# A change to a kernel

A Trainium2 kernel in raw Bass. Each change is traced through the code before it is run; then its result is given, and at the end why.

## The inputs

From the reference program:

~~~python
kernel_name = 'mk_gnn_ffn_d1_gnn_r8_cb85c2'
~~~

The reference program's inputs, by name, type and shape:

~~~text
x: float32 [384, 1024]
src: int32 [6144]
dst: int32 [6144]
edge_type_5: int32 [6144]
L0_gnn_edge_type_weights: float32 [4]
L0_gnn_wq: float32 [1024, 1024]
L0_gnn_bq: float32 [1024]
L0_gnn_wk: float32 [1024, 1024]
L0_gnn_bk: float32 [1024]
L0_gnn_wv: float32 [1024, 1024]
L0_gnn_bv: float32 [1024]
L0_gnn_wiq: float32 [1024, 1024]
L0_gnn_biq: float32 [1024]
L0_gnn_wik: float32 [1024, 1024]
L0_gnn_bik: float32 [1024]
L0_gnn_wiv: float32 [1024, 1024]
L0_gnn_biv: float32 [1024]
L0_gnn_wo: float32 [1024, 1024]
L0_gnn_bo: float32 [1024]
L0_ffn_q_w: float32 [1024, 1024]
L0_ffn_k_w: float32 [1024, 1024]
L0_ffn_v_w: float32 [64, 1024, 128]
L0_ffn_o_w: float32 [64, 128, 1024]
L0_ffn_sel_v_w: float32 [64, 1024]
L0_ffn_sel_o_w: float32 [64, 1024]
L0_ffn_route_scale: float32 [1]
~~~

## The kernel

This version passes the check below. Parts that the changes do not touch are left out, as marked.

~~~python
import concourse.bass as bass
from concourse import mybir
from contextlib import ExitStack
P = 128
N = 384
NT = N // P
D = 1024
KT = D // P
HALF = D // 2
EDGES = 6144
CHUNKS = EDGES // P
GD = 64
PAIRS = D // P
FH = 8
FE = 8
GROUPS = 2 * FH
EPS = 1e-5
GNN_SCALE = 1.0 / 8.0
FFN_SCALE = float(P) ** -0.5
NO_EDGE = -(2.0 ** 120)
RING = 3
U_PAIR = 3 * PAIRS
U_WO = U_PAIR + 3 * PAIRS
U_ROUTER = U_WO + 8
U_HEAD = U_ROUTER + 1
HEAD_UNITS = 12
BODY_UNITS = 18
U_LOOP = U_HEAD + HEAD_UNITS
U_LAST = U_LOOP + (FH - 1) * BODY_UNITS - 2
UNITS = U_LAST + 8
assert UNITS % RING == 0 and U_ROUTER % RING == 2 and BODY_UNITS % RING == 0
LN_BANKS = (6, 7, 3, 4, 5, 0)
WO_BANKS = ((3, 4, 5), (0, 1, 2))
LN_STEPS = 2 * NT
RF = 2
GF = 7
QF, KF = 5, 0
VF = ((2, 3, 4), (0, 1, 2))
SF = (5, 6, 7)
TF = (0, 1, 2)
TF_FIRST = (3, 4, 6)
OF = ((3, 4, 5), (6, 7, 3))
OF_LAST = ((0, 1, 2), (5, 6, 7))
CF = 4
PIECE = CHUNKS // PAIRS
REPEATED = 2.0 ** 20
POOL_NO_EDGE, POOL_LAST = 3, 5 + FE
class Tally:
    def __init__(self, sem):
        self.sem, self.n, self.turns = sem, 0, 0
    def add(self, instruction):
        instruction.then_inc(self.sem, 1)
        self.n += 1
    def value(self):
        return self.turns + self.n
    def enter(self, turn, per_turn):
        self.start, self.per_turn = self.n, per_turn
        self.turns = turn * per_turn
    def leave(self, turns):
        assert self.n - self.start == self.per_turn, (self.n - self.start, self.per_turn)
        self.n, self.turns = self.start + self.per_turn * turns, 0
def gnn_switch_kernel(nc, x_in, units, biases, bo, edge_type_weights, route_scale, edge_cols, src_row, dst_row, out):
    fp32, f32r, bf16 = mybir.dt.float32, mybir.dt.float32r, mybir.dt.bfloat16
    fp16, int32 = mybir.dt.float16, mybir.dt.int32
    ALU, ACT, AX = mybir.AluOpType, mybir.ActivationFunctionType, mybir.AxisListType.X
    ctx = ExitStack()
    with ctx:
        def sb(name, shape, dt):
            return ctx.enter_context(nc.sbuf_tensor(name, shape, dt))
        def sem(name):
            return ctx.enter_context(nc.semaphore(name))
        w_raw = sb("w_raw", [P, RING, D], fp32)
        w_hi = sb("w_hi", [P, RING, D], f32r)
        w_lo = sb("w_lo", [P, RING, D], f32r)
        hT_hi, hT_lo = sb("hT_hi", [P, KT, N], f32r), sb("hT_lo", [P, KT, N], f32r)
        qT_hi, qT_lo = sb("qT_hi", [P, KT, N], f32r), sb("qT_lo", [P, KT, N], f32r)
        kT_hi, kT_lo = sb("kT_hi", [P, KT, N], f32r), sb("kT_lo", [P, KT, N], f32r)
        vT_hi, vT_lo = sb("vT_hi", [P, KT, N], f32r), sb("vT_lo", [P, KT, N], f32r)
        oT_hi, oT_lo = hT_hi, hT_lo
        gc_hi, gc_lo = qT_hi, qT_lo
        q2_hi, q2_lo = sb("q2_hi", [P, N], f32r), sb("q2_lo", [P, N], f32r)
        k2_hi, k2_lo = sb("k2_hi", [P, N], f32r), sb("k2_lo", [P, N], f32r)
        v2_hi, v2_lo = sb("v2_hi", [P, NT, 2 * P], f32r), sb("v2_lo", [P, NT, 2 * P], f32r)
        pT_hi, pT_lo = sb("pT_hi", [P, 2, NT, N], f32r), sb("pT_lo", [P, 2, NT, N], f32r)
        x = sb("x", [P, NT, D], fp32)
        mask8 = sb("mask8", [P, NT, N], fp32)
        gates = mask8[:, 0, :].rearrange("p (t g) -> p t g", t=NT)
        scratch = sb("scratch", [P, 6144], fp32)
        normed = scratch[:, 3072:6144].rearrange("p (t d) -> p t d", t=NT)
        rows = scratch[:, 0:2 * PIECE * P].bitcast(int32).rearrange("p (a n) -> p a n", a=2)
        keys = scratch[:, 1536:1536 + PIECE * P]
        no_edge = scratch[:, 2304:2304 + N]
        same = scratch[:, 3072:3072 + PIECE * (PIECE + 1) * P // 4].bitcast(bf16)
        later = scratch[:, 4608:4608 + PIECE * P]
        kind = scratch[:, 5376:5376 + CHUNKS]
        picked = scratch[:, 5424:5424 + 4 * CHUNKS].rearrange("p (k c) -> p k c", k=4)
        S = scratch[:, 0:6 * N].rearrange("p (t n) -> p t n", t=6)
        v2T = scratch[:, 5760:5760 + N]
        route = scratch[:, 0:3072].rearrange("p (a g e) -> p a g e", a=8, e=FE)
        gate_rows = scratch[:, 0:3072].rearrange("p (e n) -> p e n", e=FE)
        F = scratch[:, 3072:3072 + NT * N].rearrange("p (t n) -> p t n", t=NT)
        gated = scratch[:, 4224:4224 + 2 * N].rearrange("p (b n) -> p b n", b=2)
        context = scratch[:, 4992:4992 + N]
        v_sum = scratch[:, 5376:5376 + N].rearrange("p (t d) -> p t d", t=NT)
        gateT = scratch[0:FH * FE, 5760:5760 + N]
        ident = sb("ident", [P, P], fp32)
        desc = sb("desc", [P, FE], fp32)
        diagonal = sb("diagonal", [P, NT], int32)
        bias = sb("bias", [P, 6, KT], fp32)
        edge = sb("edge", [P, 3, CHUNKS], int32)
        key = sb("key", [P, CHUNKS], fp32)
        dup = sb("dup", [P, CHUNKS], fp32)
        cell = sb("cell", [P, CHUNKS], int32)
        code = sb("code", [P, CHUNKS], int32)
        weight = sb("weight", [P, CHUNKS], fp32)
        etw = sb("etw", [P, 4], fp32)
        etw_abs = sb("etw_abs", [P, 4], fp32)
        w8 = sb("w8", [P, 4], fp32)
        rs = sb("rs", [P, 1], fp32)
        stats = sb("stats", [P, NT, 2, 6], fp32)
        moments = sb("moments", [P, NT, 2], fp32)
# ... lines 122 to 131 left out
        holds = sb("holds", [P, 6], fp32)
        best = sb("best", [P, 6, 3 * GROUPS], fp32)
        v_gate = sb("v_gate", [P, NT, FE], fp32)
        bank = [ctx.enter_context(nc.psum_tensor(f"bank{i}", [P, 512], fp32)) for i in range(8)]
        gate_rows_dram = nc.dram_tensor("gate_rows_scratch", (FH * FE, N), fp32).ap()
        mask_dram = nc.dram_tensor("mask_scratch", (N * N, 1), fp32).ap()
        raw_landed = [sem(f"raw_landed{s}") for s in range(RING)]
        hi_ready, unit_used = sem("hi_ready"), sem("unit_used")
        lo_ready = [sem(f"lo_ready{s}") for s in range(RING)]
        x0_landed = sem("x0_landed")
        x_landed = [sem(f"x_landed{t}") for t in range(NT)]
        consts_landed, bo_landed = sem("consts_landed"), sem("bo_landed")
        pool_consts, pool_step, dve_consts = sem("pool_consts"), sem("pool_step"), sem("dve_consts")
        var_ready, rstd_ready, normed_ready = sem("var_ready"), sem("rstd_ready"), sem("normed_ready")
        normed_T, hT_hi_done, hT_lo_done = sem("normed_T"), sem("hT_hi_done"), sem("hT_lo_done")
        tile_done, act_warm, last_normed = sem("tile_done"), sem("act_warm"), sem("last_normed")
        qkv_hi_done, qkv_lo_done = sem("qkv_hi_done"), sem("qkv_lo_done")
        rows_landed, keys_made = sem("rows_landed"), sem("keys_made")
        no_edge_landed, weights_ready, cells_ready = sem("no_edge_landed"), sem("weights_ready"), sem("cells_ready")
        diagonal_landed, edges_landed, mask_landed = sem("diagonal_landed"), sem("edges_landed"), sem("mask_landed")
        etw_abs_ready, etw_exp, etw_exp1, etw_log = (sem("etw_abs_ready"), sem("etw_exp"), sem("etw_exp1"),
                                                     sem("etw_log"))
        v2_cleared, dve_step = sem("v2_cleared"), sem("dve_step")
        q2_hi_done, q2_lo_done, k2_hi_done, k2_lo_done = (sem("q2_hi_done"), sem("q2_lo_done"), sem("k2_hi_done"),
                                                          sem("k2_lo_done"))
        v2T_ready, v2_back, v2_hi_done, v2_lo_done = (sem("v2T_ready"), sem("v2_back"), sem("v2_hi_done"),
# ... lines 158 to 180 left out
        def _(sp):
            def load_x(t):
                sp.dma_start(x[:, t, :], x_tiles[:, t, :]).then_inc(x_landed[t], 16)
            def load_first(s):
                sp.dma_start(w_raw[:, s, :], units[s]).then_inc(raw_landed[s], 16)
            for f in range(2):
                cols = slice(f * HALF, (f + 1) * HALF)
                sp.dma_start(x[:, 0, cols], x_tiles[:, 0, cols]).then_inc((x0_landed, x_landed[0])[f], 16)
            load_x(1)
            load_x(2)
            load_first(0)
            load_first(1)
            sp.dma_start(rows[:, 0, :], src_row[0].partition_broadcast(P)).then_inc(rows_landed, 16)
            sp.dma_start(rows[:, 1, :], dst_row[0].partition_broadcast(P)).then_inc(rows_landed, 16)
            load_first(2)
            sp.dma_start(bo_row, bo.partition_broadcast(P)).then_inc(bo_landed, 16)
            sp.wait_ge(pool_consts, POOL_NO_EDGE)
            sp.dma_start(mask_dram.rearrange("(t p n) k -> p t (n k)", t=NT, p=P),
                         no_edge.unsqueeze(1).to_broadcast([P, NT, N])).then_inc(no_edge_landed, 16)
            with sp.Fori(1, UNITS // RING) as turn:
                for s in range(RING):
                    sp.wait_ge(lo_ready[s], turn)
                    sp.dma_start(w_raw[:, s, :], units[turn * RING + s]).then_inc(raw_landed[s], 16)
            for f in range(2):
                for t in range(NT):
                    sp.wait_ge(out_added, 6 * FH + NT * f + t + 1)
                    sp.dma_start(out_tiles[:, t, f * HALF:(f + 1) * HALF],
                                 x[:, t, f * HALF:(f + 1) * HALF]).then_inc(out_stored, 16)
            sp.wait_ge(out_stored, 16 * 2 * NT)
        @block.gpsimd
        def _(pool):
            pool.memset(minus_half[:], -0.5).then_inc(pool_consts, 1)
            pool.memset(ident[:], 0.0).then_inc(pool_step, 1)
            pool.wait_ge(pool_step, 1)
            pool.affine_select(out=ident[:], in_=ident[:], compare_op=ALU.not_equal, fill=1.0, base=0,
                               pattern=[[-1, P]], channel_multiplier=1).then_inc(pool_consts, 1)
            def rstds_of(turn):
                for t in range(NT):
                    n = turn * NT + t + 1
                    pool.wait_ge(var_ready, n)
                    pool.tensor_tensor(rstd[:, t:t + 1], var_eps[:, t:t + 1], minus_half[:],
                                       ALU.pow).then_inc(pool_step, 1)
                    pool.wait_ge(pool_step, 1 + turn + n)
                    pool.tensor_tensor(shift[:, t:t + 1], neg_mean[:, t:t + 1], rstd[:, t:t + 1],
                                       ALU.mult).then_inc(rstd_ready, 1)
            def make_lo(u, s):
                pool.wait_ge(hi_ready, u + 1)
                pool.tensor_tensor(w_lo[:, s, :], w_raw[:, s, :], w_hi[:, s, :].bitcast(fp32),
                                   ALU.subtract).then_inc(lo_ready[s], 1)
            def scatter(cells, values, landed):
                pool.indirect_dma_start(out=mask_dram, out_offset=bass.IndirectOffsetOnAxis(ap=cells, axis=0),
                                        in_=values, in_offset=None, bounds_check=N * N - 1,
                                        oob_is_err=False).then_inc(landed, 16)
            pool.memset(no_edge, NO_EDGE).then_inc(pool_consts, 1)
            pool.iota(diagonal[:], pattern=[[P, NT]], base=0, channel_multiplier=1).then_inc(pool_consts, 1)
            for e in range(FE):
                pool.memset(desc[:, e:e + 1], float(FE - e)).then_inc(pool_consts, 1)
            pool.wait_ge(pool_consts, 1)
            rstds_of(0)
            pool.wait_ge(hT_hi_done, LN_STEPS)
            pool.memset(later, 1.0).then_inc(pool_step, 1)
            pool.wait_ge(pool_step, 1 + NT + 1)
            pool.affine_select(out=later, in_=later, compare_op=ALU.is_gt, fill=0.0, base=0,
                               pattern=[[1, PIECE * P]], channel_multiplier=-1).then_inc(pool_consts, 1)
            make_lo(0, 0)
            make_lo(2, 2)
            pool.wait_ge(weights_ready, 1)
            pool.wait_ge(no_edge_landed, 16)
            for t in range(NT):
                scatter(diagonal[:, t:t + 1], w8[:, 3:4], diagonal_landed)
            for j in range(PAIRS):
                u = 3 * j + 3
                make_lo(u, 0)
                pool.wait_ge(cells_ready, j + 1)
                if j == 0:
                    pool.wait_ge(diagonal_landed, 16 * NT)
                else:
                    pool.wait_ge(edges_landed, 16 * PIECE * j)
                for c in range(j * PIECE, (j + 1) * PIECE):
                    if c == j * PIECE + PIECE // 2:
                        make_lo(u + 2, 2)
                    scatter(cell[:, c:c + 1], weight[:, c:c + 1], edges_landed)
            pool.memset(v2_hi[:].bitcast(fp32), 0.0).then_inc(v2_cleared, 1)
            pool.memset(v2_lo[:].bitcast(fp32), 0.0).then_inc(v2_cleared, 1)
            with pool.Fori(U_PAIR // RING + 1, U_HEAD // RING) as turn:
                for s in range(RING):
                    make_lo(turn * RING + s, s)
            rstds_of(1)
            with pool.Fori(U_HEAD // RING, UNITS // RING) as turn:
                for s in range(RING):
                    make_lo(turn * RING + s, s)
        @block.scalar
        def _(act):
            act.wait_ge(pool_consts, 1)
            act.activation(warm[:], minus_half[:], ACT.Exp).then_inc(act_warm, 1)
            for dst, src in ((bias[:], biases), (edge[:], edge_cols),
                             (etw[:], edge_type_weights.partition_broadcast(P)),
                             (rs[:], route_scale.partition_broadcast(P))):
                act.dma_start(dst, src).then_inc(consts_landed, 16)
            def hi_at(base, step, per):
                first, turn = base
                u = first + step
                s = u % RING
                landed = 16 * (u // RING + 1)
                act.wait_ge(raw_landed[s], turn * (16 * per // RING) + landed)
                act.wait_ge(unit_used, turn * per + (u - (RING - 1)))
                act.activation(w_hi[:, s, :], w_raw[:, s, :], ACT.Copy).then_inc(hi_ready, 1)
            def hi_fixed(u, fresh=False):
                s = u % RING
                act.wait_ge(raw_landed[s], 16 * (u // RING + 1))
                if not fresh:
                    act.wait_ge(unit_used, u - (RING - 1))
                act.activation(w_hi[:, s, :], w_raw[:, s, :], ACT.Copy).then_inc(hi_ready, 1)
            def normalise(turn, t):
                act.wait_ge(rstd_ready, turn * NT + t + 1)
                act.activation(normed[:, t, :], x[:, t, :], ACT.Identity, scale=rstd[:, t:t + 1],
                               bias=shift[:, t:t + 1]).then_inc(normed_ready, 1)
            def hT_his(turn, t):
                for f in range(2):
                    n = 2 * t + f
                    act.wait_ge(normed_T, turn * LN_STEPS + n + 1)
                    act.activation(hT_hi[:, 4 * f:4 * f + 4, t * P:(t + 1) * P],
                                   bank[LN_BANKS[n]][:].rearrange("p (k n) -> p k n", k=4),
                                   ACT.Copy).then_inc(hT_hi_done, 1)
            def load_rows(piece_words):
                act.dma_start(rows[:, 0, :], src_row[piece_words].partition_broadcast(P)).then_inc(rows_landed, 16)
                act.dma_start(rows[:, 1, :], dst_row[piece_words].partition_broadcast(P)).then_inc(rows_landed, 16)
            normalise(0, 0)
            normalise(0, 1)
            hi_fixed(0, fresh=True)
            hT_his(0, 0)
            hT_his(0, 1)
            hT_his(0, 2)
            hi_fixed(1, fresh=True)
            hi_fixed(2, fresh=True)
            act.wait_ge(etw_abs_ready, 1)
            act.activation(w8[:], etw_abs[:], ACT.Exp, scale=-1.0).then_inc(etw_exp, 1)
            act.wait_ge(etw_exp1, 1)
            act.activation(etw_abs[:], w8[:], ACT.Ln).then_inc(etw_log, 1)
            with act.Fori(0, PAIRS) as j:
                for i, dst in enumerate((qT_hi, kT_hi, vT_hi)):
                    act.wait_ge(unit_used, j * 3 + i + 1)
                    act.activation(dst[:, j, :], bank[i][:, 0:N], ACT.Identity,
                                   bias=bias[:, i, bass.ds(j, 1)]).then_inc(qkv_hi_done, 1)
                    hi_at((0, j), i + 3, 3)
                act.wait_ge(keys_made, j + 1)
                load_rows(j + 1)
            def q2_hi_of(turn, b):
                act.wait_ge(unit_used, U_PAIR + 1 + turn * 3)
                act.activation(q2_hi[:], bank[6][:, 0:N], ACT.Identity, bias=b).then_inc(q2_hi_done, 1)
            def k2_hi_of(turn, b, at=6):
                act.wait_ge(unit_used, U_PAIR + 2 + turn * 3)
                act.activation(k2_hi[:], bank[at][:, 0:N], ACT.Identity, bias=b).then_inc(k2_hi_done, 1)
            def v2_hi_of(pair):
                act.wait_ge(v2_back, pair + 1)
                act.activation(v2_hi.rearrange("p t (a d) -> p t a d", a=2)[:, :, :, 0:GD],
                               bank[7][:, 0:N].rearrange("p (t a d) -> p t a d", t=NT, a=2),
                               ACT.Copy).then_inc(v2_hi_done, 1)
            def pT_hi_of(pair, head, group=None):
                banks = NT * (head if group is None else group)
                for m in range(NT):
                    act.wait_ge(probs_T, pair * 6 + NT * head + m + 1)
                    act.activation(pT_hi[:, head, m, :], bank[banks + m][:, 0:N], ACT.Copy).then_inc(pT_hi_done, 1)
            def exp_of(pair, head):
                act.wait_ge(max_ready, pair * 2 + head + 1)
                for t in range(NT):
                    c = NT * head + t
                    act.activation(S[:, c, :], S[:, c, :], ACT.Exp, bias=neg_mx[:, c:c + 1],
                                   accum_out=row_sum[:, c:c + 1]).then_inc(exp_done, 1)
            def oT_hi_of(pair, at):
                act.wait_ge(pair_out, pair + 1)
                act.activation(oT_hi[:, at, :], bank[7][:, 0:N], ACT.Copy).then_inc(oT_hi_done, 1)
# ... lines 353 to 356 left out
            act.wait_ge(bo_added, PAIRS)
            act.wait_ge(edges_landed, 16 * CHUNKS)
            act.dma_start(mask8[:], mask_dram.rearrange("(t p n) k -> p t (n k)", t=NT, p=P)).then_inc(mask_landed, 16)
            exp_of(0, 0)
            exp_of(0, 1)
# ... lines 362 to 390 left out
            act.activation(route[:, 0].rearrange("p g e -> p (g e)"), bank[RF][:, 0:N], ACT.Exp,
                           scale=-1.0).then_inc(router_exp, 1)
            def f_hi_of(dst, b, done, need):
                act.wait_ge(unit_used, need)
                act.activation(dst[:], bank[b][:, 0:N], ACT.Copy).then_inc(done, 1)
            def f_exp_of(head):
                for t in range(NT):
                    act.wait_ge(f_max, head * NT + t + 1)
                    act.activation(F[:, t, :], bank[SF[t]][:, 0:N], ACT.Exp, bias=neg_mx[:, t:t + 1],
                                   scale=FFN_SCALE, accum_out=row_sum[:, t:t + 1]).then_inc(f_exp, 1)
            def fv_hi_of(head):
                act.wait_ge(v_gated, head * 6 + 6)
                act.activation(v2_hi[:, :, 0:P], v_sum, ACT.Copy).then_inc(fv_hi_done, 1)
            def f_pT_hi_of(head, banks=TF):
                for m in range(NT):
                    act.wait_ge(f_probs_T, head * NT + m + 1)
                    act.activation(pT_hi[:, 0, m, :], bank[banks[m]][:, 0:N], ACT.Copy).then_inc(f_pT_hi, 1)
            def context_of(head):
                act.wait_ge(f_context, head + 1)
                act.activation(context, bank[CF][:, 0:N], ACT.Copy).then_inc(context_ready, 1)
            def gc_hi_of(head, e):
                act.wait_ge(gated_ready, head * FE + e + 1)
                act.activation(gc_hi[:, e, :], gated[:, e % 2, :], ACT.Copy).then_inc(gc_hi_done, 1)
            def load_gate_rows(head):
                act.dma_start(gate_rows,
                              gate_rows_dram[bass.ds(head * FE, FE), :].partition_broadcast(P)).then_inc(rows_ready, 16)
            hi_fixed(U_HEAD + 2)
            hi_fixed(U_HEAD + 3)
# ... lines 419 to 441 left out
                def his(first, end):
                    for i in range(first, end):
                        hi_at(base, i, BODY_UNITS)
# ... lines 445 to 483 left out
        def _(dve):
            step = Tally(dve_step)
            def settled():
                dve.wait_ge(step.sem, step.value())
            def layer_stats(t, f):
                step.add(dve.bn_stats(stats[:, t, f, :], x[:, t, f * HALF:(f + 1) * HALF]))
            def layer_moments(t):
                settled()
                step.add(dve.bn_aggr(moments[:, t, :], stats[:, t].rearrange("p f s -> p (f s)")))
                settled()
                step.add(dve.tensor_scalar(neg_mean[:, t:t + 1], moments[:, t, 0:1], -1.0, None, ALU.mult))
                dve.tensor_scalar(var_eps[:, t:t + 1], moments[:, t, 1:2], EPS, None, ALU.add).then_inc(var_ready, 1)
            def hT_los(turn, t):
                for f in range(2):
                    n = 2 * t + f
                    dve.wait_ge(hT_hi_done, turn * LN_STEPS + n + 1)
                    to = (slice(None), slice(4 * f, 4 * f + 4), slice(t * P, (t + 1) * P))
                    dve.tensor_tensor(hT_lo[to], bank[LN_BANKS[n]][:].rearrange("p (k n) -> p k n", k=4),
                                      hT_hi[to].bitcast(fp32), ALU.subtract).then_inc(hT_lo_done, 1)
            dve.wait_ge(x0_landed, 16)
            layer_stats(0, 0)
            for t in range(NT):
                dve.wait_ge(x_landed[t], 16)
                for f in range(0 if t else 1, 2):
                    layer_stats(t, f)
                layer_moments(t)
            dve.wait_ge(consts_landed, 16 * 4)
            dve.scalar_tensor_tensor(etw_abs[:], etw[:], -1.0, etw[:], ALU.mult, ALU.max).then_inc(etw_abs_ready, 1)
            dve.wait_ge(rstd_ready, NT)
            dve.tensor_scalar(normed[:, NT - 1, :], x[:, NT - 1, :], moments[:, NT - 1, 0:1], rstd[:, NT - 1:NT],
                              ALU.subtract, ALU.mult).then_inc(last_normed, 1)
            for t in range(NT):
                hT_los(0, t)
            def make_lo(turn):
                dve.wait_ge(hi_ready, turn * RING + 2)
                dve.tensor_tensor(w_lo[:, 1, :], w_raw[:, 1, :], w_hi[:, 1, :].bitcast(fp32),
                                  ALU.subtract).then_inc(lo_ready[1], 1)
            make_lo(0)
            dve.wait_ge(pool_consts, POOL_LAST)
            step.add(dve.tensor_copy(key[:], edge[:, 1, :]))
            step.add(dve.tensor_scalar(diagonal[:], diagonal[:], float(N + 1), None, ALU.mult))
            step.add(dve.tensor_scalar(code[:], edge[:, 2, :], 3.0, None, ALU.add))
            settled()
            step.add(dve.scalar_tensor_tensor(key[:], edge[:, 0, :], float(N), key[:], ALU.mult, ALU.add))
            step.add(dve.tensor_scalar(code[:], code[:], 3, None, ALU.bitwise_and))
            settled()
            step.add(dve.tensor_copy(kind, code[:]))
            dve.wait_ge(etw_exp, 1)
            dve.tensor_scalar(w8[:], w8[:], 1.0, None, ALU.add).then_inc(etw_exp1, 1)
            dve.wait_ge(bo_landed, 16)
            def qkv_lo_of(j, i, dst, hi):
                dve.wait_ge(qkv_hi_done, j * 3 + i + 1)
                dve.scalar_tensor_tensor(dst[:, j, :], bank[i][:, 0:N], bias[:, i, bass.ds(j, 1)],
                                         hi[:, j, :].bitcast(fp32), ALU.add, ALU.subtract).then_inc(qkv_lo_done, 1)
            def key_row(j):
                dve.wait_ge(rows_landed, j * 32 + 32)
                dve.scalar_tensor_tensor(keys, rows[:, 0, :], float(N), rows[:, 1, :], ALU.mult,
                                         ALU.add).then_inc(keys_made, 1)
            def repeats(j, first, end):
                dve.wait_ge(keys_made, j + 1)
                for c in range(first, end):
                    at, wide = j * PIECE + c, (PIECE - c) * P
                    start = wide * (PIECE - c - 1) // 2
                    step.add(dve.scalar_tensor_tensor(same[:, start:start + wide], keys[:, c * P:PIECE * P],
                                                      key[:, bass.ds(at, 1)], later[:, 0:wide],
                                                      ALU.is_equal, ALU.mult, accum_out=dup[:, bass.ds(at, 1)]))
            def cells_of(j):
                of_j = bass.ds(j * PIECE, PIECE)
                settled()
                dve.scalar_tensor_tensor(cell[:, of_j], dup[:, of_j], REPEATED, key[:, of_j], ALU.mult,
                                         ALU.add).then_inc(cells_ready, 1)
            def add_bo(j):
                of_j = bass.ds(j * P, P)
                dve.tensor_tensor(x[:, :, of_j], x[:, :, of_j],
                                  bo_row[:, of_j].unsqueeze(1).to_broadcast([P, NT, P]), ALU.add).then_inc(bo_added, 1)
            key_row(0)
            repeats(0, 0, PIECE)
            cells_of(0)
            dve.wait_ge(etw_log, 1)
            step.add(dve.scalar_tensor_tensor(w8[:], etw[:], 0.0, etw_abs[:], ALU.max, ALU.add))
            settled()
            step.add(dve.tensor_scalar(w8[:], w8[:], 8.0, None, ALU.mult))
            settled()
            for k in range(4):
                step.add(dve.tensor_scalar(picked[:, k, :], kind, float(k), w8[:, k:k + 1], ALU.is_equal, ALU.mult))
            settled()
            step.add(dve.tensor_tensor(picked[:, 0:2, :], picked[:, 0:2, :], picked[:, 2:4, :], ALU.add))
            settled()
            dve.tensor_tensor(weight[:], picked[:, 0, :], picked[:, 1, :], ALU.add).then_inc(weights_ready, 1)
            dve.wait_ge(normed_ready, NT - 1)
            dve.wait_ge(last_normed, 1)
            with dve.Fori(0, PAIRS - 1) as j:
                step.enter(j, PIECE)
                key_row(j + 1)
                repeats(j + 1, 0, 2)
                qkv_lo_of(j, 0, qT_lo, qT_hi)
                repeats(j + 1, 2, PIECE)
                cells_of(j + 1)
                qkv_lo_of(j, 1, kT_lo, kT_hi)
                make_lo(j + 1)
                qkv_lo_of(j, 2, vT_lo, vT_hi)
                add_bo(j)
            step.leave(PAIRS - 1)
            qkv_lo_of(PAIRS - 1, 0, qT_lo, qT_hi)
            qkv_lo_of(PAIRS - 1, 1, kT_lo, kT_hi)
            make_lo(PAIRS)
            qkv_lo_of(PAIRS - 1, 2, vT_lo, vT_hi)
            add_bo(PAIRS - 1)
            def split_lo(dst, src, hi, b, done):
                if b is None:
                    dve.tensor_tensor(dst, src, hi.bitcast(fp32), ALU.subtract).then_inc(done, 1)
                else:
                    dve.scalar_tensor_tensor(dst, src, b, hi.bitcast(fp32), ALU.add, ALU.subtract).then_inc(done, 1)
            def v2_lo_of(pair):
                dve.wait_ge(v2_hi_done, pair + 1)
                split_lo(v2_lo.rearrange("p t (a d) -> p t a d", a=2)[:, :, :, 0:GD],
                         bank[7][:, 0:N].rearrange("p (t a d) -> p t a d", t=NT, a=2),
                         v2_hi.rearrange("p t (a d) -> p t a d", a=2)[:, :, :, 0:GD], None, v2_lo_done)
            def pT_lo_of(pair, head, group=None):
                banks = NT * (head if group is None else group)
                for m in range(NT):
                    dve.wait_ge(pT_hi_done, pair * 6 + NT * head + m + 1)
                    split_lo(pT_lo[:, head, m, :], bank[banks + m][:, 0:N], pT_hi[:, head, m, :], None, pT_lo_done)
            def max_of(pair, head):
                for t in range(NT):
                    c = NT * head + t
                    dve.wait_ge(scores_done, pair * 6 + 2 * t + head + 1)
                    step.add(dve.memset(holds[:, c:c + 1], 0.0))
                    dve.wait_ge(mask_landed, 16)
                    step.add(dve.tensor_tensor_reduce(S[:, c, :], bank[c][:, 0:N], mask8[:, t, :], scale=GNN_SCALE,
                                                      scalar=-3e38, op0=ALU.add, op1=ALU.max,
                                                      accum_out=mx[:, c:c + 1]))
                settled()
                dve.tensor_scalar(neg_mx[:, NT * head:NT * head + NT], mx[:, NT * head:NT * head + NT], -1.0, None,
                                  ALU.mult).then_inc(max_ready, 1)
            def norm_of(pair, head):
                cs = slice(NT * head, NT * head + NT)
                dve.wait_ge(exp_done, pair * 6 + NT * head + NT)
                step.add(dve.reciprocal(inv_sum[:, cs], row_sum[:, cs]))
                settled()
                for c in range(NT * head, NT * head + NT):
                    dve.tensor_scalar(S[:, c, :], S[:, c, :], inv_sum[:, c:c + 1], None,
                                      ALU.mult).then_inc(norm_done, 1)
            def v2T_of(pair, b):
                dve.wait_ge(unit_used, pair * 3 + (U_PAIR + 3))
                dve.tensor_scalar(v2T, bank[7][:, 0:N], b, None, ALU.add).then_inc(v2T_ready, 1)
            def q2_lo_of(pair, b):
                dve.wait_ge(q2_hi_done, pair + 1)
                split_lo(q2_lo[:], bank[6][:, 0:N], q2_hi[:], b, q2_lo_done)
            def k2_lo_of(pair, b, at=6):
                dve.wait_ge(k2_hi_done, pair + 1)
                split_lo(k2_lo[:], bank[at][:, 0:N], k2_hi[:], b, k2_lo_done)
            def oT_lo_of(pair, at):
                dve.wait_ge(oT_hi_done, pair + 1)
                split_lo(oT_lo[:, at, :], bank[7][:, 0:N], oT_hi[:, at, :], None, oT_lo_done)
# ... lines 639 to 664 left out
            def add_gnn(f, t):
                dve.tensor_tensor(x[:, t, f * HALF:(f + 1) * HALF], bank[WO_BANKS[f][t]][:, 0:HALF],
                                  x[:, t, f * HALF:(f + 1) * HALF], ALU.add).then_inc(out_added, 1)
# ... lines 668 to 684 left out
            G = NT * GROUPS
            probs, ranked, pick1, rest, pick2 = (route[:, a] for a in range(5))
            top1, top2, rank, total, scale1, scale2 = (best[:, a, :] for a in range(6))
            def spread(a):
                return a.unsqueeze(2).to_broadcast([P, G, FE])
# ... lines 690 to 724 left out
            dve.tensor_tensor(gates.rearrange("p t (g e) -> p (t g) e", e=FE), pick1, pick2,
                              ALU.add).then_inc(gates_ready, 1)
            def f_lo_of(dst, hi, b, hi_done, lo_done, head):
                dve.wait_ge(hi_done, head + 1)
                split_lo(dst[:], bank[b][:, 0:N], hi[:], None, lo_done)
            def gate_copy(head):
                step.add(dve.tensor_copy(v_gate[:], gates[:, :, bass.ds(head * FE, FE)]))
# ... lines 732 to 749 left out
            def f_max_of(head):
                for t in range(NT):
                    dve.wait_ge(f_scores, head * NT + t + 1)
                    step.add(dve.tensor_reduce(mx[:, t:t + 1], bank[SF[t]][:, 0:N], AX, ALU.max))
                    settled()
                    dve.tensor_scalar(neg_mx[:, t:t + 1], mx[:, t:t + 1], -FFN_SCALE, None,
                                      ALU.mult).then_inc(f_max, 1)
            def f_norm_of(head):
                dve.wait_ge(f_exp, head * NT + NT)
                step.add(dve.reciprocal(inv_sum[:, 0:NT], row_sum[:, 0:NT]))
                settled()
                for t in range(NT):
                    dve.tensor_scalar(F[:, t, :], F[:, t, :], inv_sum[:, t:t + 1], None,
                                      ALU.mult).then_inc(f_norm, 1)
            def fv_lo_of(head):
                dve.wait_ge(fv_hi_done, head + 1)
                split_lo(v2_lo[:, :, 0:P], v_sum, v2_hi[:, :, 0:P], None, fv_lo_done)
            def f_pT_lo_of(head, banks=TF):
                for m in range(NT):
                    dve.wait_ge(f_pT_hi, head * NT + m + 1)
                    split_lo(pT_lo[:, 0, m, :], bank[banks[m]][:, 0:N], pT_hi[:, 0, m, :], None, f_pT_lo)
            def gate_context(head, e):
                if e == 0:
                    dve.wait_ge(context_ready, head + 1)
                    dve.wait_ge(rows_ready, head * 16 + 16)
                if e >= 2:
                    dve.wait_ge(gc_lo_done, head * FE + e - 1)
                dve.tensor_tensor(gated[:, e % 2, :], context, gate_rows[:, e, :], ALU.mult).then_inc(gated_ready, 1)
            def gc_lo_of(head, e):
                dve.wait_ge(gc_hi_done, head * FE + e + 1)
                split_lo(gc_lo[:, e, :], gated[:, e % 2, :], gc_hi[:, e, :], None, gc_lo_done)
            def gate_contexts(head, first=0, end=FE):
                if first == 0:
                    gate_context(head, 0)
                for e in range(first, end):
                    if e + 1 < FE:
                        gate_context(head, e + 1)
                    gc_lo_of(head, e)
            def add_out_tile(f, t, banks):
                dve.tensor_tensor(x[:, t, f * HALF:(f + 1) * HALF], bank[banks[t]][:, 0:HALF],
                                  x[:, t, f * HALF:(f + 1) * HALF], ALU.add).then_inc(out_added, 1)
            def add_out(f, need, banks):
                dve.wait_ge(unit_used, need)
                for t in range(NT):
                    add_out_tile(f, t, banks)
# ... lines 795 to 798 left out
            dve.wait_ge(gates_T, 1)
            dve.tensor_copy(gateT, bank[GF][0:FH * FE, 0:N]).then_inc(gateT_ready, 1)
            gate_values(0, 0, U_HEAD + 6)
            f_max_of(0)
# ... lines 803 to 841 left out
        def _(pe):
            def three(dst, a_hi, a_lo, b_hi, b_lo, first, last):
                pe.matmul(dst, a_hi, b_hi, start=first, stop=False)
                pe.matmul(dst, a_hi, b_lo, start=False, stop=False)
                return pe.matmul(dst, a_lo, b_hi, start=False, stop=last)
            def unit_ready(turns, u):
                pe.wait_ge(lo_ready[u % RING], turns + (u // RING + 1))
                return u % RING
# ... lines 850 to 880 left out
            def turn(dst, src):
                return pe.transpose(dst, src, ident[:])
# ... lines 883 to 924 left out
            def values_back(pair):
                pe.wait_ge(v2T_ready, pair + 1)
                for t in range(NT):
                    last = turn(bank[7][:, t * P:(t + 1) * P], v2T[:, t * P:(t + 1) * P])
                last.then_inc(v2_back, 1)
# ... lines 930 to 955 left out
            def project(n, second_half=None):
                row_unit(0, U_WO + n, WO_BANKS[n // 4], oT_hi, oT_lo, n % 4,
                         second_half=second_half)
# ... lines 959 to 988 left out
            def values_units(head, g, turns, u, experts=range(4), third=None):
                if g:
                    third = (v_gated, head * 6 + 1)
                for i in experts:
                    row_unit(turns, u + 4 * g + i, VF[g], hT_hi, hT_lo, i, third)
# ... lines 994 to 1000 left out
            def f_probs_of(head, banks=TF):
                pe.wait_ge(f_norm, head * NT + NT)
                for m in range(NT):
                    for t in range(NT):
                        last = turn(bank[banks[m]][:, t * P:(t + 1) * P], F[:, t, m * P:(m + 1) * P])
                    last.then_inc(f_probs_T, 1)
# ... lines 1007 to 1013 left out
            def output_units(head, f, turns, u, parts=range(4)):
                for i in parts:
                    row_unit(turns, u + i, OF[f], gc_hi, gc_lo, i,
                             (out_added, head * 6 + 7) if f else None)
# ... lines 1018 to 1072 left out
def kernel(**inputs):
# ... lines 1074 to 1079 left out
    def column_units(w):
        o = w.shape[0] // P
        return w.reshape(o, P, KT, P).transpose(0, 3, 2, 1).reshape(o, P, D)
    def row_units(w):
        o = w.shape[1] // HALF
        return w.reshape(4, 2, P, o, HALF).transpose(3, 0, 2, 1, 4).reshape(o * 4, P, D)
    def by_turns(*lots):
        return np.stack(lots, axis=1).reshape(-1, P, D)
# ... lines 1088 to 1116 left out
    args = [nc.dram_tensor(f"in_{name}", v.shape, mybir.dt.from_np(v.dtype), kind="ExternalInput").ap()
            for name, v in arrays.items()]
    out = nc.dram_tensor("out_x", (N, D), mybir.dt.float32, kind="ExternalOutput").ap()
# ... lines 1120 to 1123 left out
~~~

## The check

Each version is built for the chip and then run in the instruction-level simulator with its race detector on. The run must end, and the outputs must be finite and agree with the reference within bounds. A version can fail by a data race, a semaphore race, a deadlock, NaN or inf, wrong values, a read of memory that it has not written, or a refusal by the build. The simulator fills memory that was never written with NaN and refuses most reads of bytes that still belong to an earlier tile. The race detector takes semaphore waits and drains, with what follows from them, as order. Queue order serves between TensorE's matmuls and transposes, except in the row-tile case below; on another engine it does not order a compute instruction's write after an earlier compute instruction's read, whatever the distance. It also counts as data races, when nothing orders them, two engines on one PSUM bank and 32-partition quadrant, reads included; two matmuls from different row tiles of one tiling mode into one bank and quadrant; and two Pool instructions in which different Q7 cores both read or both write the same 16 partitions, the cores being counted from each operand's start partition. A wait on an engine's compute instruction covers its earlier compute instructions. Most reads of SBUF or PSUM bytes last written under another tensor's name are refused, padding included.

## Change 1, to the kernel above

~~~diff
--- before.py
+++ after.py
@@ -44,7 +44,6 @@
 CF = 4
 PIECE = CHUNKS // PAIRS
 REPEATED = 2.0 ** 20
-POOL_NO_EDGE, POOL_LAST = 3, 5 + FE
 class Tally:
     def __init__(self, sem):
         self.sem, self.n, self.turns = sem, 0, 0
@@ -84,15 +83,14 @@
         pT_hi, pT_lo = sb("pT_hi", [P, 2, NT, N], f32r), sb("pT_lo", [P, 2, NT, N], f32r)
         x = sb("x", [P, NT, D], fp32)
         mask8 = sb("mask8", [P, NT, N], fp32)
+        no_edge = mask8[:].rearrange("p t n -> p (t n)")[:, 0:5 * P]
         gates = mask8[:, 0, :].rearrange("p (t g) -> p t g", t=NT)
         scratch = sb("scratch", [P, 6144], fp32)
         normed = scratch[:, 3072:6144].rearrange("p (t d) -> p t d", t=NT)
         rows = scratch[:, 0:2 * PIECE * P].bitcast(int32).rearrange("p (a n) -> p a n", a=2)
         keys = scratch[:, 1536:1536 + PIECE * P]
-        no_edge = scratch[:, 2304:2304 + N]
         same = scratch[:, 3072:3072 + PIECE * (PIECE + 1) * P // 4].bitcast(bf16)
-        later = scratch[:, 4608:4608 + PIECE * P]
-        kind = scratch[:, 5376:5376 + CHUNKS]
+        later = scratch[:, 2304:2304 + PIECE * P]
         picked = scratch[:, 5424:5424 + 4 * CHUNKS].rearrange("p (k c) -> p k c", k=4)
         S = scratch[:, 0:6 * N].rearrange("p (t n) -> p t n", t=6)
         v2T = scratch[:, 5760:5760 + N]
@@ -105,13 +103,13 @@
         gateT = scratch[0:FH * FE, 5760:5760 + N]
         ident = sb("ident", [P, P], fp32)
         desc = sb("desc", [P, FE], fp32)
-        diagonal = sb("diagonal", [P, NT], int32)
         bias = sb("bias", [P, 6, KT], fp32)
         edge = sb("edge", [P, 3, CHUNKS], int32)
         key = sb("key", [P, CHUNKS], fp32)
         dup = sb("dup", [P, CHUNKS], fp32)
         cell = sb("cell", [P, CHUNKS], int32)
         code = sb("code", [P, CHUNKS], int32)
+        kind = sb("kind", [P, CHUNKS], fp32)
         weight = sb("weight", [P, CHUNKS], fp32)
         etw = sb("etw", [P, 4], fp32)
         etw_abs = sb("etw_abs", [P, 4], fp32)
@@ -147,8 +145,9 @@
         tile_done, act_warm, last_normed = sem("tile_done"), sem("act_warm"), sem("last_normed")
         qkv_hi_done, qkv_lo_done = sem("qkv_hi_done"), sem("qkv_lo_done")
         rows_landed, keys_made = sem("rows_landed"), sem("keys_made")
-        no_edge_landed, weights_ready, cells_ready = sem("no_edge_landed"), sem("weights_ready"), sem("cells_ready")
-        diagonal_landed, edges_landed, mask_landed = sem("diagonal_landed"), sem("edges_landed"), sem("mask_landed")
+        no_edge_ready, no_edge_landed = sem("no_edge_ready"), sem("no_edge_landed")
+        weights_ready, cells_ready = sem("weights_ready"), sem("cells_ready")
+        edge_landed, edges_landed, mask_landed = sem("edge_landed"), sem("edges_landed"), sem("mask_landed")
         etw_abs_ready, etw_exp, etw_exp1, etw_log = (sem("etw_abs_ready"), sem("etw_exp"), sem("etw_exp1"),
                                                      sem("etw_log"))
         v2_cleared, dve_step = sem("v2_cleared"), sem("dve_step")
@@ -194,9 +193,6 @@
             sp.dma_start(rows[:, 1, :], dst_row[0].partition_broadcast(P)).then_inc(rows_landed, 16)
             load_first(2)
             sp.dma_start(bo_row, bo.partition_broadcast(P)).then_inc(bo_landed, 16)
-            sp.wait_ge(pool_consts, POOL_NO_EDGE)
-            sp.dma_start(mask_dram.rearrange("(t p n) k -> p t (n k)", t=NT, p=P),
-                         no_edge.unsqueeze(1).to_broadcast([P, NT, N])).then_inc(no_edge_landed, 16)
             with sp.Fori(1, UNITS // RING) as turn:
                 for s in range(RING):
                     sp.wait_ge(lo_ready[s], turn)
@@ -220,7 +216,7 @@
                     pool.wait_ge(var_ready, n)
                     pool.tensor_tensor(rstd[:, t:t + 1], var_eps[:, t:t + 1], minus_half[:],
                                        ALU.pow).then_inc(pool_step, 1)
-                    pool.wait_ge(pool_step, 1 + turn + n)
+                    pool.wait_ge(pool_step, 3 + n)
                     pool.tensor_tensor(shift[:, t:t + 1], neg_mean[:, t:t + 1], rstd[:, t:t + 1],
                                        ALU.mult).then_inc(rstd_ready, 1)
             def make_lo(u, s):
@@ -231,38 +227,34 @@
                 pool.indirect_dma_start(out=mask_dram, out_offset=bass.IndirectOffsetOnAxis(ap=cells, axis=0),
                                         in_=values, in_offset=None, bounds_check=N * N - 1,
                                         oob_is_err=False).then_inc(landed, 16)
-            pool.memset(no_edge, NO_EDGE).then_inc(pool_consts, 1)
-            pool.iota(diagonal[:], pattern=[[P, NT]], base=0, channel_multiplier=1).then_inc(pool_consts, 1)
+            pool.memset(later, 1.0).then_inc(pool_step, 1)
+            pool.memset(no_edge, NO_EDGE).then_inc(pool_step, 1)
+            pool.wait_ge(pool_step, 3)
+            pool.affine_select(out=no_edge[:, 2 * P:3 * P], in_=no_edge[:, 2 * P:3 * P], compare_op=ALU.not_equal, fill=0.0,
+                               base=0, pattern=[[-1, P]], channel_multiplier=1).then_inc(pool_consts, 1)
+            pool.affine_select(out=later, in_=later, compare_op=ALU.is_gt, fill=0.0, base=0,
+                               pattern=[[1, PIECE * P]], channel_multiplier=-1).then_inc(pool_consts, 1)
             for e in range(FE):
                 pool.memset(desc[:, e:e + 1], float(FE - e)).then_inc(pool_consts, 1)
             pool.wait_ge(pool_consts, 1)
             rstds_of(0)
-            pool.wait_ge(hT_hi_done, LN_STEPS)
-            pool.memset(later, 1.0).then_inc(pool_step, 1)
-            pool.wait_ge(pool_step, 1 + NT + 1)
-            pool.affine_select(out=later, in_=later, compare_op=ALU.is_gt, fill=0.0, base=0,
-                               pattern=[[1, PIECE * P]], channel_multiplier=-1).then_inc(pool_consts, 1)
             make_lo(0, 0)
             make_lo(2, 2)
+            make_lo(3, 0)
             pool.wait_ge(weights_ready, 1)
-            pool.wait_ge(no_edge_landed, 16)
-            for t in range(NT):
-                scatter(diagonal[:, t:t + 1], w8[:, 3:4], diagonal_landed)
+            pool.wait_ge(no_edge_landed, 16 * NT)
             for j in range(PAIRS):
-                u = 3 * j + 3
-                make_lo(u, 0)
                 pool.wait_ge(cells_ready, j + 1)
-                if j == 0:
-                    pool.wait_ge(diagonal_landed, 16 * NT)
-                else:
+                if j > 0:
                     pool.wait_ge(edges_landed, 16 * PIECE * j)
                 for c in range(j * PIECE, (j + 1) * PIECE):
-                    if c == j * PIECE + PIECE // 2:
-                        make_lo(u + 2, 2)
                     scatter(cell[:, c:c + 1], weight[:, c:c + 1], edges_landed)
+                make_lo(3 * j + 6, 0)
+            make_lo(U_PAIR + 4, 1)
+            make_lo(U_PAIR + 5, 2)
             pool.memset(v2_hi[:].bitcast(fp32), 0.0).then_inc(v2_cleared, 1)
             pool.memset(v2_lo[:].bitcast(fp32), 0.0).then_inc(v2_cleared, 1)
-            with pool.Fori(U_PAIR // RING + 1, U_HEAD // RING) as turn:
+            with pool.Fori(U_PAIR // RING + 2, U_HEAD // RING) as turn:
                 for s in range(RING):
                     make_lo(turn * RING + s, s)
             rstds_of(1)
@@ -273,8 +265,8 @@
         def _(act):
             act.wait_ge(pool_consts, 1)
             act.activation(warm[:], minus_half[:], ACT.Exp).then_inc(act_warm, 1)
-            for dst, src in ((bias[:], biases), (edge[:], edge_cols),
-                             (etw[:], edge_type_weights.partition_broadcast(P)),
+            act.dma_start(edge[:], edge_cols).then_inc(edge_landed, 16)
+            for dst, src in ((etw[:], edge_type_weights.partition_broadcast(P)), (bias[:], biases),
                              (rs[:], route_scale.partition_broadcast(P))):
                 act.dma_start(dst, src).then_inc(consts_landed, 16)
             def hi_at(base, step, per):
@@ -312,19 +304,24 @@
             hT_his(0, 1)
             hT_his(0, 2)
             hi_fixed(1, fresh=True)
-            hi_fixed(2, fresh=True)
             act.wait_ge(etw_abs_ready, 1)
             act.activation(w8[:], etw_abs[:], ACT.Exp, scale=-1.0).then_inc(etw_exp, 1)
+            hi_fixed(2, fresh=True)
             act.wait_ge(etw_exp1, 1)
             act.activation(etw_abs[:], w8[:], ACT.Ln).then_inc(etw_log, 1)
+            act.wait_ge(no_edge_ready, 1)
+            for t in range(NT):
+                act.dma_start(mask_dram[t * P * N:(t + 1) * P * N].rearrange("(p n) k -> p (n k)", p=P),
+                              no_edge[:, (2 - t) * P:(5 - t) * P]).then_inc(no_edge_landed, 16)
             with act.Fori(0, PAIRS) as j:
                 for i, dst in enumerate((qT_hi, kT_hi, vT_hi)):
                     act.wait_ge(unit_used, j * 3 + i + 1)
                     act.activation(dst[:, j, :], bank[i][:, 0:N], ACT.Identity,
                                    bias=bias[:, i, bass.ds(j, 1)]).then_inc(qkv_hi_done, 1)
                     hi_at((0, j), i + 3, 3)
-                act.wait_ge(keys_made, j + 1)
-                load_rows(j + 1)
+                    if i == 0:
+                        act.wait_ge(keys_made, j + 1)
+                        load_rows(j + 1)
             def q2_hi_of(turn, b):
                 act.wait_ge(unit_used, U_PAIR + 1 + turn * 3)
                 act.activation(q2_hi[:], bank[6][:, 0:N], ACT.Identity, bias=b).then_inc(q2_hi_done, 1)
@@ -502,35 +499,36 @@
                                       hT_hi[to].bitcast(fp32), ALU.subtract).then_inc(hT_lo_done, 1)
             dve.wait_ge(x0_landed, 16)
             layer_stats(0, 0)
-            for t in range(NT):
+            dve.wait_ge(x_landed[0], 16)
+            layer_stats(0, 1)
+            layer_moments(0)
+            dve.wait_ge(edge_landed, 16)
+            step.add(dve.tensor_copy(key[:], edge[:, 1, :]))
+            step.add(dve.tensor_scalar(code[:], edge[:, 2, :], 3.0, None, ALU.add))
+            settled()
+            step.add(dve.scalar_tensor_tensor(key[:], edge[:, 0, :], float(N), key[:], ALU.mult, ALU.add))
+            step.add(dve.tensor_scalar(code[:], code[:], 3, None, ALU.bitwise_and))
+            settled()
+            step.add(dve.tensor_copy(kind[:], code[:]))
+            for t in range(1, NT):
                 dve.wait_ge(x_landed[t], 16)
-                for f in range(0 if t else 1, 2):
-                    layer_stats(t, f)
+                layer_stats(t, 0)
+                layer_stats(t, 1)
                 layer_moments(t)
-            dve.wait_ge(consts_landed, 16 * 4)
+            dve.wait_ge(consts_landed, 16 * 3)
             dve.scalar_tensor_tensor(etw_abs[:], etw[:], -1.0, etw[:], ALU.mult, ALU.max).then_inc(etw_abs_ready, 1)
             dve.wait_ge(rstd_ready, NT)
             dve.tensor_scalar(normed[:, NT - 1, :], x[:, NT - 1, :], moments[:, NT - 1, 0:1], rstd[:, NT - 1:NT],
                               ALU.subtract, ALU.mult).then_inc(last_normed, 1)
             for t in range(NT):
                 hT_los(0, t)
-            def make_lo(turn):
-                dve.wait_ge(hi_ready, turn * RING + 2)
-                dve.tensor_tensor(w_lo[:, 1, :], w_raw[:, 1, :], w_hi[:, 1, :].bitcast(fp32),
-                                  ALU.subtract).then_inc(lo_ready[1], 1)
-            make_lo(0)
-            dve.wait_ge(pool_consts, POOL_LAST)
-            step.add(dve.tensor_copy(key[:], edge[:, 1, :]))
-            step.add(dve.tensor_scalar(diagonal[:], diagonal[:], float(N + 1), None, ALU.mult))
-            step.add(dve.tensor_scalar(code[:], edge[:, 2, :], 3.0, None, ALU.add))
-            settled()
-            step.add(dve.scalar_tensor_tensor(key[:], edge[:, 0, :], float(N), key[:], ALU.mult, ALU.add))
-            step.add(dve.tensor_scalar(code[:], code[:], 3, None, ALU.bitwise_and))
-            settled()
-            step.add(dve.tensor_copy(kind, code[:]))
+            def make_lo(turn, s):
+                dve.wait_ge(hi_ready, turn * RING + (s + 1))
+                dve.tensor_tensor(w_lo[:, s, :], w_raw[:, s, :], w_hi[:, s, :].bitcast(fp32),
+                                  ALU.subtract).then_inc(lo_ready[s], 1)
+            make_lo(0, 1)
             dve.wait_ge(etw_exp, 1)
             dve.tensor_scalar(w8[:], w8[:], 1.0, None, ALU.add).then_inc(etw_exp1, 1)
-            dve.wait_ge(bo_landed, 16)
             def qkv_lo_of(j, i, dst, hi):
                 dve.wait_ge(qkv_hi_done, j * 3 + i + 1)
                 dve.scalar_tensor_tensor(dst[:, j, :], bank[i][:, 0:N], bias[:, i, bass.ds(j, 1)],
@@ -556,39 +554,44 @@
                 of_j = bass.ds(j * P, P)
                 dve.tensor_tensor(x[:, :, of_j], x[:, :, of_j],
                                   bo_row[:, of_j].unsqueeze(1).to_broadcast([P, NT, P]), ALU.add).then_inc(bo_added, 1)
+            dve.wait_ge(pool_consts, 4 + FE)
             key_row(0)
-            repeats(0, 0, PIECE)
-            cells_of(0)
             dve.wait_ge(etw_log, 1)
             step.add(dve.scalar_tensor_tensor(w8[:], etw[:], 0.0, etw_abs[:], ALU.max, ALU.add))
             settled()
             step.add(dve.tensor_scalar(w8[:], w8[:], 8.0, None, ALU.mult))
             settled()
+            diagonal = no_edge[:, 2 * P:3 * P]
+            dve.scalar_tensor_tensor(diagonal, ident[:], w8[:, 3:4], diagonal, ALU.mult, ALU.add).then_inc(no_edge_ready, 1)
             for k in range(4):
-                step.add(dve.tensor_scalar(picked[:, k, :], kind, float(k), w8[:, k:k + 1], ALU.is_equal, ALU.mult))
-            settled()
-            step.add(dve.tensor_tensor(picked[:, 0:2, :], picked[:, 0:2, :], picked[:, 2:4, :], ALU.add))
-            settled()
-            dve.tensor_tensor(weight[:], picked[:, 0, :], picked[:, 1, :], ALU.add).then_inc(weights_ready, 1)
+                step.add(dve.tensor_scalar(picked[:, k, :], kind[:], float(k), w8[:, k:k + 1], ALU.is_equal, ALU.mult))
             dve.wait_ge(normed_ready, NT - 1)
             dve.wait_ge(last_normed, 1)
-            with dve.Fori(0, PAIRS - 1) as j:
-                step.enter(j, PIECE)
-                key_row(j + 1)
-                repeats(j + 1, 0, 2)
+            repeats(0, 0, 2)
+            step.add(dve.tensor_tensor(picked[:, 0:2, :], picked[:, 0:2, :], picked[:, 2:4, :], ALU.add))
+            qkv_lo_of(0, 0, qT_lo, qT_hi)
+            repeats(0, 2, PIECE)
+            cells_of(0)
+            dve.tensor_tensor(weight[:], picked[:, 0, :], picked[:, 1, :], ALU.add).then_inc(weights_ready, 1)
+            qkv_lo_of(0, 1, kT_lo, kT_hi)
+            dve.wait_ge(bo_landed, 16)
+            add_bo(0)
+            make_lo(1, 1)
+            qkv_lo_of(0, 2, vT_lo, vT_hi)
+            with dve.Fori(1, PAIRS) as j:
+                step.enter(j - 1, PIECE)
+                key_row(j)
+                repeats(j, 0, 2)
+                make_lo(j, 2)
                 qkv_lo_of(j, 0, qT_lo, qT_hi)
-                repeats(j + 1, 2, PIECE)
-                cells_of(j + 1)
+                repeats(j, 2, PIECE)
+                cells_of(j)
                 qkv_lo_of(j, 1, kT_lo, kT_hi)
-                make_lo(j + 1)
+                add_bo(j)
+                make_lo(j + 1, 1)
                 qkv_lo_of(j, 2, vT_lo, vT_hi)
-                add_bo(j)
             step.leave(PAIRS - 1)
-            qkv_lo_of(PAIRS - 1, 0, qT_lo, qT_hi)
-            qkv_lo_of(PAIRS - 1, 1, kT_lo, kT_hi)
-            make_lo(PAIRS)
-            qkv_lo_of(PAIRS - 1, 2, vT_lo, vT_hi)
-            add_bo(PAIRS - 1)
+            make_lo(PAIRS, 2)
             def split_lo(dst, src, hi, b, done):
                 if b is None:
                     dve.tensor_tensor(dst, src, hi.bitcast(fp32), ALU.subtract).then_inc(done, 1)
~~~

### Trace

1. The diff, hunk by hunk.
 - `POOL_NO_EDGE, POOL_LAST` go.
 - `no_edge` moves from scratch to mask8 columns 0..639. `later` moves to scratch 2304..3071. `kind` becomes its own tensor, and the `diagonal` tensor goes.
 - Semaphores `no_edge_ready` and `edge_landed` are new; `diagonal_landed` goes.
 - SP loses the mask fill, and ACT issues three fills instead.
 - Pool builds `later` and the `no_edge` diagonal hole early, changes its `pool_step` numbers, and takes units of slots 0, 1 and 2 in a new order.
 - ACT splits the constant loads, moves `hi_fixed(2)`, and moves `load_rows` to i = 0.
 - DVE computes key, code and kind earlier, writes the diagonal, rotates the pair loop to j = 1..7 and takes slot 2.

2. Pool counts. `pool_step` is 1 after the ident memset, 2 after `later` and 3 after `no_edge`, and `wait_ge(pool_step, 3)` covers both selects. In `rstds_of(0)`, n = 1, 2, 3 gives 4, 5, 6. In `rstds_of(1)`, n = 4..6 gives 7..9. All equal `3 + n`. `pool_consts` counts minus_half 1, ident 2, hole 3, later 4 and desc 12, and DVE waits for `4 + FE` = 12. It closes.

3. Is the mask content the same? The hole is at column 2P+p, where p-n = 0 inside the block. DVE writes `ident*w8[:,3] + diagonal`, which is w8 on the diagonal and NO_EDGE off it. Fill t reads columns (2-t)P..(5-t)P, so n = tP+p receives the diagonal value, and the last column is 639. Each side has 128 x 384 elements. The values match the removed scatter.

4. Who orders mask8? DVE waits for 12 constants before writing the diagonal, and ACT waits for `no_edge_ready`. Pool waits `no_edge_landed` at 48, which is all three fills, before any edge scatter. ACT reloads mask8 only after `edges_landed` reaches 16*48, so the fills have finished reading. `bo_row`, however, is declared in lines left out, and `act.wait_ge(bo_added, PAIRS)` stands before the mask8 load. Whether `bo_row` shares mask8 is not printed, so no fault is derived from it.

5. Scratch. rows take 0..1535, keys 1536..2303, `later` 2304..3071, and normed starts at 3072. `later` no longer touches normed, so dropping the `hT_hi_done` wait is sound there. picked (5424..5615) lies in normed tile 2. DVE reaches it after `hT_los`, whose `hT_hi_done` waits follow the transposes that read normed. `same` comes after those too.

6. Units. Pool slot 0 takes 0, 3, then 3j+6 = 6..27. DVE slot 1 takes 1, 4, then 7..25, and Pool takes 28. Slot 2 is Pool 2, DVE 5..23, DVE 26 and Pool 29. The Pool Fori starts at turn 10, u = 30. Every unit from 0 to 29 appears once. When a slot changes hands, for example DVE's u = 5, `hi_ready` 6 follows a raw load that waited `lo_ready[2]` at 1, so the increments are ordered.

7. Can the loop lock? Before trip 0, ACT passes `no_edge_ready` because, after `etw_exp1`, DVE needs only rows, constants and `etw_log` for it. ACT then makes hi 3, finds `keys_made` 1 and loads rows 1. Pool's `make_lo(3, 0)` needs `hi_ready` 4, which is available. DVE qkv_lo(0,0) needs `qkv_hi_done` 1. `make_lo(1,1)` needs `hi_ready` 5, from ACT's i = 1.
 At j = 4, DVE `key_row(4)` needs 160 from the load issued in ACT's trip 3. `make_lo(4,2)` needs `hi_ready` 15, which is u = 14 from trip 3. `make_lo(5,1)` needs 17, u = 16, ACT trip 4 i = 1. Pool's u = 18 needs ACT trip 5 i = 0, which needs unit 15, made in Pool's trip 3.
 At j = 7, `make_lo(8,1)` needs 26, and after the loop `make_lo(8,2)` needs 27. No cycle appears.

8. After the loop, Pool needs hi 27, 28 and 29 before `v2_cleared`. ACT's code there is left out, so its position relative to a clear wait cannot be checked.

9. Rows and keys. `load_rows(j+1)` follows `keys_made` j+1, so its overwrite follows the read. `key_row(j)` overwrites keys after `cells_of(j-1)` called `settled()`. The Tally enters with (j-1)*6, so trip 1 waits start+6 and trip 7 waits start+42; `leave(7)` adds 42. bo_added totals 1+7 = 8.

10. Is picked still ordered? The four `picked[:, k, :]` writes were followed by `settled()`. Now come waits on `normed_ready` and `last_normed`, then `repeats(0, 0, 2)`, whose `keys_made` 1 predates the writes, and then the add that reads picked[:, 2:4] and rewrites picked[:, 0:2]. No semaphore wait covers the four writes. Two DVE instructions, 768 and 640 columns wide, lie between. The Trainium skill's page "VectorE: DVE Perf Modes" says that a semaphore or one intervening DVE op removes the stale read. The check's stated rule denies queue order for a write after a read at any distance. This is a read and a write after a write, with no earlier reader of picked[:, 0:2]. The values should be right, but the detector's treatment is not fully stated, so the doubt remains open.

11. The later `weight` add reads picked after `cells_of(0)`, whose `settled()` includes the first add's increment. `weights_ready` follows it.

12. Constants. `consts_landed` 48 covers etw, bias and rs, and ACT's use of bias follows `etw_abs_ready`. `edge_landed` 16 precedes the key and code reads. kind is written before the `settled()` in `layer_moments(1)`, so the picks read it in order. add_bo(0) follows `bo_landed` and the normed waits, which cover the readers of x.

13. Space. The large tensors make 207,360 bytes, and the printed small ones bring it to about 211,150. kind adds 192 and diagonal frees 12. The skill's 208 KiB is 212,992, and about ten small hidden tensors fit. The new operands are legal: Pool works in SBUF only, and the DMAs are plain fp32.

14. Weighing. No printed line gives a certain failure. The riskiest access is the picked add of step 10, which rests on the two intervening instructions rather than a wait. Next are the unseen home of `bo_row` and ACT's unseen order around `v2_cleared`. The counts, hand-overs and mask contents all close, so the forecast leans narrowly to a pass, with a data race as the main alternative.

Verdict before the run: it passes the check (chance of passing: 56 in 100).

### Result

The version failed with a data race.

~~~text
RaceCondition: Single-core race (core 0)
WRITE(mask8) without proper synchronization with prior op WRITE(mask8) which is Pool instruction #10, but this WRITE is only synchronized with Pool instructions through #4. The current op is SDMA packets on HWDGE queue of SP (qSPDynamicHW) engines 0,1,2,3,4,5,6,7,8,9,10,11,12,13,14,15 (#9 on engine 0).
Prior Instruction I-115 :  PL Memset out=[dt.float32@mask8_set:[[1152, 128], [1, 640]]] mode=Const constant=4219469824  update:S[pool_step]++1
Current Instruction I-61 :  SP DMACopy out=[dt.float32@mask8_set:[[1152, 128], [1, 1024]]] in=[dt.float32@in_bo_set:[[0, 128], [1, 1024]]] queue=qSPDynamicHW mode=Copy oob_is_err=True cce_op=AluOpType.bypass single_packet=False ant_dge_precooked=True  update:S[bo_landed]+=16
~~~

## Trying a fix

The current op is SP's load of `bo_row`: `in_bo_set` into 1024 columns of `mask8`, updating `bo_landed`. The prior op, Pool #10, is `memset(no_edge, NO_EDGE)`: 640 columns, constant 4219469824 (-2^120), `pool_step`. Trace step 4 left this sharing open. The change moved `no_edge` to `mask8` columns 0..639, inside the 1024 that `bo_row` takes of 1152, and only 128 columns remain. SP no longer waits on Pool there, so the load may also destroy `no_edge` while the hole, DVE's diagonal or ACT's fills use it. A wait for the memset alone is too little: `bo_row` must come after all three fills have read, `no_edge_landed` 48. The wait belongs before SP's load, the only printed writer of `bo_row`. Printed tensors leave too little room for a separate 2560-byte strip.

~~~diff
--- before.py
+++ after.py
@@ -193,4 +193,5 @@
             sp.dma_start(rows[:, 1, :], dst_row[0].partition_broadcast(P)).then_inc(rows_landed, 16)
             load_first(2)
+            sp.wait_ge(no_edge_landed, 16 * NT)
             sp.dma_start(bo_row, bo.partition_broadcast(P)).then_inc(bo_landed, 16)
             with sp.Fori(1, UNITS // RING) as turn:
~~~

The fills follow `no_edge_ready`, which follows Pool's writes through `pool_consts` 12, so count 48 orders the load after every write and read of `no_edge`. SP now holds units 3 onward until then, but the fills need only units 0 to 2, rows and constants, already issued; DVE waits for `bo_landed` after `no_edge_ready`, so no cycle appears. Space is unchanged. The remaining risks are the unwaited `picked` add of step 10 and the left-out lines. Chance of passing: 74 in 100.

The patched version failed with a data race.

~~~text
RaceCondition: Single-core race (core 0)
READ(scratch) without proper synchronization with prior op WRITE(scratch) which is DVE instruction #35, but this READ is only synchronized with DVE instructions through #33.
Prior Instruction I-1108 : DVE TensorScalarPtr out=[dt.float32@scratch_set+5424:[[6144, 128], [1, 48]]] in=[dt.float32@kind_set:[[48, 128], [1, 48]], 0, dt.float32@w8_set:[[4, 128], [1, 1]]] op0=AluOpType.is_equal reverse0=False op1=AluOpType.mult reverse1=False apply_transpose=False is_tensor_scalar_addr=False is_scalar_tensor_tensor=False is_tensor_tensor_scan=False negate_second_output=False  update:S[dve_step]++1
Current Instruction I-1117 : DVE TensorTensor out=[dt.float32@scratch_set+5424:[[6144, 128], [1, 96]]] in=[dt.float32@scratch_set+5424:[[6144, 128], [1, 96]], dt.float32@scratch_set+5520:[[6144, 128], [1, 96]]] op=AluOpType.add  update:S[dve_step]++1
~~~

### A second try, on top of the first

The first fault is gone: no line names `bo_row` or `mask8` now, and a second fault that it hid shows, the doubt of trace step 10. The prior op, DVE #35, writes 48 columns at scratch 5424, so it is `picked[:, 0, :]`, the k = 0 pick. The current op adds 96 columns at 5424 and at 5520, `picked[:, 0:2, :] + picked[:, 2:4, :]`, while DVE is synchronized with itself only through #33. The change dropped the `settled()` between picks and add; the waits on `normed_ready`, `last_normed` and `keys_made` cover none of the four picks, and two intervening `repeats` instructions are not counted as order. The repair is a wait on `dve_step` covering all four. Directly before the add would serve too; after the picks is the old place. The later `weight` add already follows the `settled()` in `cells_of(0)`.

~~~diff
--- before.py
+++ after.py
@@ -567,4 +567,5 @@
             for k in range(4):
                 step.add(dve.tensor_scalar(picked[:, k, :], kind[:], float(k), w8[:, k:k + 1], ALU.is_equal, ALU.mult))
+            settled()
             dve.wait_ge(normed_ready, NT - 1)
             dve.wait_ge(last_normed, 1)
~~~

All four picks increment `dve_step` through `step.add`, so the restored `settled()` waits for exactly their count and orders both the reads and the rewrite of `picked`. It waits only on earlier DVE instructions, adds no increment and takes no space, so Tally numbers stay and no deadlock can come of it. What could still fail is a third fault later, in the rotated pair loop, the slot hand-overs or the left-out lines; the printed counts close there. Chance of passing: 77 in 100.

The patched version passed the check.

The pass bears out both patches: each later run lost the race that the line before it was meant to order. The patched version was not run on a chip. It cures both faults of the check, though by the measurement named below the values of the `picked` add may have been right on a chip without the second wait. It gives up an overlap: SP's bias load and unit loads from 3 on wait for the fills. "SP no longer waits on Pool there" is false: `sp.wait_ge(pool_consts, POOL_NO_EDGE)` stood after that load. "only units 0 to 2, rows and constants" omits x.

## Why change 1 failed

The first rule is the check's: two writes to the same bytes by different agents need an order made by waits or drains, or by what follows from them. Each user of a borrowed buffer must be finished before the next one writes. Order alone is enough here, because the bias can land after the last fill has read and before `add_bo(0)`. On a chip the unordered form can do harm: the memset landing last destroys bias, and the load landing last destroys fill data. The code settles this; no chip was run. Before the change `no_edge` lay in scratch, apart from the bias, and mask8's later load waited on `bo_added`.

The second rule is again the check's: it takes waits and drains as order, and the first patched run shows that DVE instructions in between do not stand in for one between a write and a later read on DVE. In the reported pair there are five: the other three picks and two of `repeats`. Before the change a `settled()` stood between the picks and the add.

The trace in hindsight. Step 4 reached the place and dropped it: "Whether `bo_row` shares mask8 is not printed, so no fault is derived from it." The declaration is left out, but two printed facts point to the alias. `act.wait_ge(bo_added, PAIRS)` stands before the DMA into `mask8[:]`, which reads as protection of bias bytes there. Step 13's own sum makes another home unlikely: 207,360 bytes plus 3,956 of printed small tensors is 211,316, leaving about 1,500 below about 212,800, and a separate `bo_row` of 1024 fp32 needs 4,096. Step 13 asked only whether small hidden tensors fit.

Step 10 named the `picked` add, left it open, and step 14 still leaned to a pass. The first patched run refused that add, so the doubt was a real failure of this check. The step's "the detector's treatment is not fully stated" does not hold: the check names waits and drains as order and grants queue order only between TensorE instructions. With that, step 14's "No printed line gives a certain failure" is false too. The Trainium skill's page "VectorE: DVE Perf Modes" says that one intervening DVE op removes the stale read; that speaks for the values on a chip, not for the race detector.

To carry over. When a temporary moves into a buffer that looks idle, find who already borrows it: a wait on an unrelated name before the buffer's own load, or a space total too tight for a separate tensor, points to an alias. Then check both lifetimes as well as the order of the writes. When a wait between a write and its reader on one engine other than TensorE is dropped, look for another wait or a drain that covers the write; distance is neither.
